# Reordering of the per-batch work on four engines in the routing phase (bias add, gate, expert weight transposes)

A Trainium2 kernel in raw Bass, reviewed for correctness before it was run.

## The reference

~~~python
import numpy as np
import jax
import jax.numpy as jnp
def _softmax(x, axis=-1):
    return jax.nn.softmax(x, axis=axis)
def _gelu(x):
    return jax.nn.gelu(x, approximate=True)
def _silu(x):
    return jax.nn.silu(x)
def _sigmoid(x):
    return jax.nn.sigmoid(x)
def _layernorm(x, axis=-1, eps=1e-05):
    m = jnp.mean(x, axis=axis, keepdims=True)
    v = jnp.var(x, axis=axis, keepdims=True)
    return (x - m) / jnp.sqrt(v + eps)
def _scatter_add(tgt, idx, src, axis=0):
    return tgt.at[idx].add(src)
def _segment_sum(src, seg, n):
    return jax.ops.segment_sum(src, seg, n)
kernel_name = 'mk_decoder_preln_d1_seqx_r4_6b45a3'
def setup_inputs(seed: int=0):
    np.random.seed(seed)
    _w = jnp.asarray
    def _rec_inputs():
        import jax
        import jax.numpy as jnp
        _rk = jax.random.key(seed)
        x = -0.0002928 + 1 * jax.random.normal(jax.random.fold_in(_rk, 1), (8, 512, 256), jnp.float32)
        _lenS = 512 - jax.random.randint(jax.random.fold_in(_rk, 7), (8,), 0, max(1, 512 // 4) + 1, jnp.int32)
        _lenS2 = 512 - jax.random.randint(jax.random.fold_in(_rk, 8), (8,), 0, max(1, 512 // 4) + 1, jnp.int32)
        _ctx_1024P = jax.random.normal(jax.random.fold_in(_rk, 11), (8, 16, 256), jnp.float32)
        _ctx_1024c = jax.random.dirichlet(jax.random.fold_in(_rk, 511), 0.3 * jnp.ones((16,), jnp.float32), (8, 512))
        _ctx_1024t = jnp.einsum('bsk,bkd->bsd', _ctx_1024c, _ctx_1024P)
        _ctx_1024t = _ctx_1024t * jax.lax.rsqrt(jnp.mean(jnp.square(_ctx_1024t)) + 1e-12) * 0.953939
        ctx_1024 = -1.39393e-06 + 0.999914 * (_ctx_1024t + 0.3 * jax.random.normal(jax.random.fold_in(_rk, 611), (8, 512, 256), jnp.float32))
        _validS = jnp.arange(512)[None, :] < _lenS[:, None]
        _validS2 = jnp.arange(512)[None, :] < _lenS2[:, None]
        _causal = jnp.tril(jnp.ones((512, 512), dtype=bool))
        mask_Bx1xSxS2_ik1 = jnp.where(jnp.broadcast_to(_validS2[:, None, None, :], (8, 1, 512, 512)), 1, 0).astype(jnp.int32)
        return (x, ctx_1024, mask_Bx1xSxS2_ik1)
    x, ctx_1024, mask_Bx1xSxS2_ik1 = _rec_inputs()
    def _L0_attn_setup():
        import jax, jax.numpy as jnp
        import numpy as np
        B, S, E = (4, 512, 256)
        HIDDEN = 256
        HEADS = 16
        key = jax.random.key(seed)
        k0, k1, k2, k3, k4 = jax.random.split(key, 5)
        inputs = jax.random.normal(k0, (B, S, E), dtype=jnp.float32)
        W_qkv = jax.random.normal(k1, (E, 3 * HIDDEN), dtype=jnp.float32) * 0.02
        b_qkv = jnp.zeros((3 * HIDDEN,), dtype=jnp.float32)
        W_out = jax.random.normal(k2, (HIDDEN, HIDDEN), dtype=jnp.float32) * 0.02
        b_out = jnp.zeros((HIDDEN,), dtype=jnp.float32)
        return {'inputs': inputs, 'W_qkv': W_qkv, 'b_qkv': b_qkv, 'W_out': W_out, 'b_out': b_out}
    _L0_attn_all = _L0_attn_setup()
    _L0_attn_in = {k: v for k, v in _L0_attn_all.items() if k in ('W_qkv', 'b_qkv', 'W_out', 'b_out')}
    del _L0_attn_all
    def _L0_xattn_setup():
        import jax, jax.numpy as jnp
        import numpy as np
        B, S, E, H = (2, 512, 256, 16)
        D = E // H
        key = jax.random.key(seed)
        ks = jax.random.split(key, 14)
        inp = {'query': jax.random.normal(ks[0], (B, S, E), jnp.float32), 'key': jax.random.normal(ks[1], (B, S, E), jnp.float32), 'value': jax.random.normal(ks[2], (B, S, E), jnp.float32), 'adj': jax.random.normal(ks[3], (S, S), jnp.float32), 'mask': jax.random.randint(ks[4], (B, 1, S, S), 0, 2, jnp.int32)}
        sc = 1.0 / np.sqrt(E)
        inp['Wq'] = jax.random.normal(ks[5], (E, E), jnp.float32) * sc
        inp['bq'] = jax.random.normal(ks[6], (E,), jnp.float32) * sc
        inp['Wk'] = jax.random.normal(ks[7], (E, E), jnp.float32) * sc
        inp['bk'] = jax.random.normal(ks[8], (E,), jnp.float32) * sc
        inp['Wv'] = jax.random.normal(ks[9], (E, E), jnp.float32) * sc
        inp['bv'] = jax.random.normal(ks[10], (E,), jnp.float32) * sc
        inp['Wo'] = jax.random.normal(ks[11], (E, E), jnp.float32) * sc
        inp['bo'] = jax.random.normal(ks[12], (E,), jnp.float32) * sc
        return inp
    _L0_xattn_all = _L0_xattn_setup()
    _L0_xattn_in = {k: v for k, v in _L0_xattn_all.items() if k in ('adj', 'Wq', 'bq', 'Wk', 'bk', 'Wv', 'bv', 'Wo', 'bo')}
    del _L0_xattn_all
    def _L0_ffn_setup():
        import jax, jax.numpy as jnp
        import numpy as np
        E = 8
        TOP_K = 2
        ROUTE_SCALE = 1.0
        ALPHA = 1.702
        LIMIT = 7.0
        D = 256
        F = 256
        B, S = (2, 256)
        def swiglu(h):
            g = jnp.minimum(h[..., ::2], LIMIT)
            l = jnp.clip(h[..., 1::2], -LIMIT, LIMIT)
            return g * jax.nn.sigmoid(ALPHA * g) * (l + 1.0)
        if __name__ == '__main__':
            out = reference(**setup_inputs())
            print(out.shape, out.dtype)
        key = jax.random.key(seed)
        ks = jax.random.split(key, 16)
        sd = 1.0 / np.sqrt(D)
        sf = 1.0 / np.sqrt(F)
        return {'x': jax.random.normal(ks[0], (B, S, D), jnp.float32), 'gate_w': jax.random.normal(ks[1], (E, D), jnp.float32) * sd, 'gate_b': jax.random.normal(ks[2], (E,), jnp.float32) * 0.01, 'w1': jax.random.normal(ks[3], (E, 2 * F, D), jnp.float32) * sd, 'b1': jax.random.normal(ks[4], (E, 2 * F), jnp.float32) * 0.01, 'w3': jax.random.normal(ks[5], (E, 2 * F, D), jnp.float32) * sd, 'b3': jax.random.normal(ks[6], (E, 2 * F), jnp.float32) * 0.01, 'w2': jax.random.normal(ks[7], (E, D, F), jnp.float32) * sf, 'b2': jax.random.normal(ks[8], (E, D), jnp.float32) * 0.01, 'sw1': jax.random.normal(ks[9], (2 * F, D), jnp.float32) * sd, 'sb1': jax.random.normal(ks[10], (2 * F,), jnp.float32) * 0.01, 'sw3': jax.random.normal(ks[11], (2 * F, D), jnp.float32) * sd, 'sb3': jax.random.normal(ks[12], (2 * F,), jnp.float32) * 0.01, 'sw2': jax.random.normal(ks[13], (D, F), jnp.float32) * sf, 'sb2': jax.random.normal(ks[14], (D,), jnp.float32) * 0.01}
    _L0_ffn_all = _L0_ffn_setup()
    _L0_ffn_in = {k: v for k, v in _L0_ffn_all.items() if k in ('gate_w', 'gate_b', 'w1', 'b1', 'w3', 'b3', 'w2', 'b2', 'sw1', 'sb1', 'sw3', 'sb3', 'sw2', 'sb2')}
    del _L0_ffn_all
    return {'x': x, 'ctx_1024': ctx_1024, 'mask_Bx1xSxS2_ik1': mask_Bx1xSxS2_ik1, 'L0_attn_W_qkv': _L0_attn_in['W_qkv'], 'L0_attn_b_qkv': _L0_attn_in['b_qkv'], 'L0_attn_W_out': _L0_attn_in['W_out'], 'L0_attn_b_out': _L0_attn_in['b_out'], 'L0_xattn_adj': _L0_xattn_in['adj'], 'L0_xattn_Wq': _L0_xattn_in['Wq'], 'L0_xattn_bq': _L0_xattn_in['bq'], 'L0_xattn_Wk': _L0_xattn_in['Wk'], 'L0_xattn_bk': _L0_xattn_in['bk'], 'L0_xattn_Wv': _L0_xattn_in['Wv'], 'L0_xattn_bv': _L0_xattn_in['bv'], 'L0_xattn_Wo': _L0_xattn_in['Wo'], 'L0_xattn_bo': _L0_xattn_in['bo'], 'L0_ffn_gate_w': _L0_ffn_in['gate_w'], 'L0_ffn_gate_b': _L0_ffn_in['gate_b'], 'L0_ffn_w1': _L0_ffn_in['w1'], 'L0_ffn_b1': _L0_ffn_in['b1'], 'L0_ffn_w3': _L0_ffn_in['w3'], 'L0_ffn_b3': _L0_ffn_in['b3'], 'L0_ffn_w2': _L0_ffn_in['w2'], 'L0_ffn_b2': _L0_ffn_in['b2'], 'L0_ffn_sw1': _L0_ffn_in['sw1'], 'L0_ffn_sb1': _L0_ffn_in['sb1'], 'L0_ffn_sw3': _L0_ffn_in['sw3'], 'L0_ffn_sb3': _L0_ffn_in['sb3'], 'L0_ffn_sw2': _L0_ffn_in['sw2'], 'L0_ffn_sb2': _L0_ffn_in['sb2']}
def reference(x, ctx_1024, mask_Bx1xSxS2_ik1, L0_attn_W_qkv, L0_attn_b_qkv, L0_attn_W_out, L0_attn_b_out, L0_xattn_adj, L0_xattn_Wq, L0_xattn_bq, L0_xattn_Wk, L0_xattn_bk, L0_xattn_Wv, L0_xattn_bv, L0_xattn_Wo, L0_xattn_bo, L0_ffn_gate_w, L0_ffn_gate_b, L0_ffn_w1, L0_ffn_b1, L0_ffn_w3, L0_ffn_b3, L0_ffn_w2, L0_ffn_b2, L0_ffn_sw1, L0_ffn_sb1, L0_ffn_sw3, L0_ffn_sb3, L0_ffn_sw2, L0_ffn_sb2):
    import jax
    import jax.numpy as jnp
    def _L0_attn_ref(inputs, W_qkv, b_qkv, W_out, b_out):
        import jax, jax.numpy as jnp
        import numpy as np
        B, S, E = (4, 512, 256)
        HIDDEN = 256
        HEADS = 16
        Bv, Sv, Ev = inputs.shape
        x = inputs @ W_qkv + b_qkv
        x = x.reshape(Bv, HEADS, Sv, -1)
        q, k, v = jnp.split(x, 3, axis=-1)
        scale = (2 * HIDDEN) ** (-0.5)
        qk = jnp.einsum('bhse,bhte->bhst', q, k) * scale
        mask = jnp.triu(jnp.full((Sv, Sv), -jnp.inf, dtype=qk.dtype), k=1)
        attn = jax.nn.softmax(qk + mask, axis=-1)
        sa = jnp.einsum('bhst,bhte->bhse', attn, v).reshape(Bv, Sv, -1)
        return sa @ W_out + b_out
    def _L0_xattn_ref(query, key, value, adj, mask, Wq, bq, Wk, bk, Wv, bv, Wo, bo):
        import jax, jax.numpy as jnp
        import numpy as np
        B, S, E, H = (2, 512, 256, 16)
        D = E // H
        b, s, _ = query.shape
        def heads(x, W, bias):
            y = jnp.einsum('bse,ef->bsf', x, W.T) + bias
            return y.reshape(b, s, H, D).transpose(0, 2, 1, 3)
        Q = heads(query, Wq, bq)
        K = heads(key, Wk, bk)
        V = heads(value, Wv, bv)
        scores = jnp.einsum('bhqd,bhkd->bhqk', Q, K) / jnp.sqrt(jnp.float32(D))
        scores = scores + adj[None, None, :, :]
        scores = jnp.where(mask == 0, jnp.float32(-jnp.inf), scores)
        weights = jax.nn.softmax(scores, axis=-1)
        out = jnp.einsum('bhqk,bhkd->bhqd', weights, V)
        out = out.transpose(0, 2, 1, 3).reshape(b, s, E)
        return jnp.einsum('bse,ef->bsf', out, Wo.T) + bo
    def _L0_ffn_ref(x, gate_w, gate_b, w1, b1, w3, b3, w2, b2, sw1, sb1, sw3, sb3, sw2, sb2):
        import jax, jax.numpy as jnp
        import numpy as np
        E = 8
        TOP_K = 2
        ROUTE_SCALE = 1.0
        ALPHA = 1.702
        LIMIT = 7.0
        D = 256
        F = 256
        B, S = (2, 256)
        def swiglu(h):
            g = jnp.minimum(h[..., ::2], LIMIT)
            l = jnp.clip(h[..., 1::2], -LIMIT, LIMIT)
            return g * jax.nn.sigmoid(ALPHA * g) * (l + 1.0)
        if __name__ == '__main__':
            out = reference(**setup_inputs())
            print(out.shape, out.dtype)
        inp_shape = x.shape
        xt = x.reshape(-1, D)
        logits = xt @ gate_w.T
        scores = jax.nn.softmax(logits.astype(jnp.float32), axis=-1)
        biased = scores + gate_b.astype(jnp.float32)
        idx = jax.lax.top_k(biased, TOP_K)[1]
        weights = (jnp.take_along_axis(scores, idx, axis=-1) * ROUTE_SCALE).astype(x.dtype)
        cw = jnp.sum(jax.nn.one_hot(idx, E, dtype=x.dtype) * weights[..., None], axis=1)
        h1 = jnp.einsum('td,efd->etf', xt, w1) + b1[:, None, :]
        h3 = jnp.einsum('td,efd->etf', xt, w3) + b3[:, None, :]
        a = swiglu(h1 * h3)
        y = jnp.einsum('etf,edf->etd', a, w2) + b2[:, None, :]
        routed = jnp.einsum('te,etd->td', cw, y)
        sh = swiglu((xt @ sw1.T + sb1) * (xt @ sw3.T + sb3))
        shared = sh @ sw2.T + sb2
        return (routed + shared).reshape(inp_shape)
    x = x + _L0_attn_ref(_layernorm(x, axis=-1), L0_attn_W_qkv, L0_attn_b_qkv, L0_attn_W_out, L0_attn_b_out)
    x = x + _L0_xattn_ref(_layernorm(x, axis=-1), ctx_1024, ctx_1024, L0_xattn_adj, mask_Bx1xSxS2_ik1, L0_xattn_Wq, L0_xattn_bq, L0_xattn_Wk, L0_xattn_bk, L0_xattn_Wv, L0_xattn_bv, L0_xattn_Wo, L0_xattn_bo)
    x = x + _L0_ffn_ref(_layernorm(x, axis=-1), L0_ffn_gate_w, L0_ffn_gate_b, L0_ffn_w1, L0_ffn_b1, L0_ffn_w3, L0_ffn_b3, L0_ffn_w2, L0_ffn_b2, L0_ffn_sw1, L0_ffn_sb1, L0_ffn_sw3, L0_ffn_sb3, L0_ffn_sw2, L0_ffn_sb2)
    return x
_drawn_inputs = setup_inputs
def setup_inputs(seed=0):
    import zlib
    import numpy as np
    out = dict(_drawn_inputs(seed))
    spreads = {'L0_attn_b_qkv': (0.0, 0.438), 'L0_attn_b_out': (0.0, 0.1)}
    factors = {'L0_attn_W_qkv': 3.048,
     'L0_xattn_bk': 8.0,
     'L0_ffn_b1': 8.0,
     'L0_ffn_b3': 8.0,
     'L0_ffn_b2': 8.0,
     'L0_ffn_sb1': 7.106,
     'L0_ffn_sb3': 7.401,
     'L0_ffn_sb2': 8.0}
    for name, (base, spread) in spreads.items():
        noise = np.random.default_rng([zlib.crc32(name.encode()), seed]).standard_normal(out[name].shape)
        drawn = base * np.exp(spread * noise) if base else spread * noise
        out[name] = jnp.asarray(drawn.astype(out[name].dtype))
    for name, factor in factors.items():
        out[name] = (out[name] * factor).astype(out[name].dtype)
    return out
~~~

## The kernel before

This version passed the check below.

Parts that the change does not touch are left out, as marked.

~~~python
from contextlib import ExitStack
import concourse.bass as bass
from concourse import mybir
ALU = mybir.AluOpType
ACT = mybir.ActivationFunctionType
F32 = mybir.dt.float32
BF16 = mybir.dt.bfloat16
I32 = mybir.dt.int32
U32 = mybir.dt.uint32
AX_X = mybir.AxisListType.X
P = 128
B, S, D = 8, 512, 256
HEADS, HD = 16, 16
TT = S // P
DK = D // P
NE = 8
TOPK = 2
NX = NE + 1
FF = 256
MF = FF // P
ROUTED = -(-((TOPK * B * S + NE * (P - 1)) // P) // TT) * TT
NTILES = B * TT + ROUTED
ROW = D + 4
QUAD = 4
NQUAD = HEADS // QUAD
UNITS = HEADS * TT
NPART = 3
Q_SLOTS = (0, 1, 2, 0, 0, 1)
K_SLOTS = (2, 1, 0, 0, 1, 0)
NS = len(Q_SLOTS)
STACK_DMAS = 1 + NS - NPART
EPS = 1e-5
FILL = -1e30
HUGE = 3e38
class Scope:
# ... lines 36 to 38 left out
    def sb(self, name, shape, dt=F32):
        return self.ctx.enter_context(self.nc.sbuf_tensor(f"{self.tag}_{name}", shape, dt))
    def ps(self, name, shape, dt=F32):
        return self.ctx.enter_context(self.nc.psum_tensor(f"{self.tag}_{name}", shape, dt))
    def sem(self, name):
        self.sems.append(self.nc.alloc_semaphore(name=f"{self.tag}_{name}"))
# ... lines 45 to 174 left out
def project_self(nc, w, k, scratch):
    with ExitStack() as c:
# ... lines 177 to 190 left out
        with nc.Block() as block:
# ... lines 192 to 209 left out
            def norm(dve, b):
# ... lines 211 to 214 left out
                norm_apply(nc, dve, lambda t: x[:, t], lambda t: xn[:, t], mv, sd, rstd, sd_done, rstd_done, xn_done, b)
            def add_bias(dve, b):
                for t in range(TT):
                    dve.wait_ge(acc_done, b * TT + t + 1)
# ... lines 219 to 223 left out
            def _(dve):
                norm(dve, 0)
                def batch(b):
                    norm(dve, b + 1)
                    add_bias(dve, b)
                over_batches(dve, batch, B - 1)
                add_bias(dve, B - 1)
            @block.scalar
            def _(act):
                def batch(b):
                    norm_sqrt(nc, act, k, mv, sd, mv_done, sd_done, b)
                    for c_ in range(DK):
                        act.wait_ge(turned, b + 1)
                        if c_ == 0:
                            act.wait_ge(acc_done, b * TT)
                        nc.scalar.copy(xnT[:, c_], tp[:, c_]).then_inc(xnT_done, 1)
                over_batches(act, batch)
            @block.tensor
# ... lines 242 to 263 left out
def split_self(nc, w, k, scratch):
    with ExitStack() as c:
        s = Scope(nc, c, "ss")
        G = 2
        GH = HEADS // G
# ... lines 269 to 278 left out
        U = 2 * G
        with nc.Block() as block:
# ... lines 281 to 319 left out
            def _(act):
                def batch(b):
                    for u in range(U):
                        act.wait_ge(turned, b * U + u + 1)
                        act.wait_ge(stored[u], b * 16)
                        nc.scalar.copy(parts[:, u, place(u % 2, 0)], tp[:, u]).then_inc(hi_done, 1)
                        act.wait_ge(rest_done, b * U + u + 1)
                        nc.scalar.copy(parts[:, u, place(u % 2, 1)], rest[:, u]).then_inc(mid_done, 1)
                over_batches(act, batch)
            @block.vector
# ... lines 330 to 349 left out
def attention(nc, w, k, scratch, cross):
    with ExitStack() as c:
        s = Scope(nc, c, "xa" if cross else "sa")
        NSC, NPT, NA, NP_, NM = 2, 4, 4, 8, UNITS
        TURN, COPY = 3, 4
        PV_AT = (7, 11, 15, 3)
# ... lines 356 to 379 left out
        q_in, k_in, v_in, o_out = ([s.sem(f"{n}{i}") for i in range(2)] for n in ("q_in", "k_in", "v_in", "o_out"))
        (ones_done, sc_done, neg_done, prob_done, turned, copied_d, copied_a, pv_done, oT_done, oturned, rsum_done,
         o_done) = (s.sem(n) for n in ("ones_done", "sc_done", "neg_done", "prob_done", "turned", "copied_d",
                                       "copied_a", "pv_done", "oT_done", "oturned", "rsum_done", "o_done"))
        QU = QUAD * TT
        def width(t):
            return S if cross else (t + 1) * P
        ON_DVE = (0, 3, 6) if cross else (0, 2, 4, 6)
# ... lines 388 to 392 left out
        def wait_copied(eng, b, j):
            for sem, dve_side in ((copied_d, True), (copied_a, False)):
                value = b * copied_by(UNITS - 1, dve_side) + copied_by(j, dve_side)
                if not isinstance(value, int) or value > 0:
# ... lines 397 to 409 left out
        with nc.Block() as block:
# ... lines 411 to 519 left out
            def dve_steps(dve, b, js, first):
                for j in js:
                    q, jj, t = j // QU, j % QU, j % TT
                    if j < UNITS:
                        W = width(t)
# ... lines 525 to 567 left out
            def copy_out(eng, copy, sem, b, i, first):
# ... lines 569 to 572 left out
                W = width(it)
                copy(pT[:, iq % 2, ih, it, 0:W // P].rearrange("p a s -> p (a s)"), ptp[:, i % NPT, 0:W]).then_inc(sem, 1)
            block.vector(steps(dve_steps))
            def act_steps(act, b, js, first):
                for j in js:
                    q, jj, t = j // QU, j % QU, j % TT
                    if j < UNITS:
                        W = width(t)
# ... lines 581 to 586 left out
                    if not (first and i < 0) and i < UNITS and not on_dve(i):
                        copy_out(act, nc.scalar.copy, copied_a, b, i, first)
                    if jj == 4 and not (first and q < 2) and q - 2 < NQUAD:
                        act.wait_ge(pv_done, b * NQUAD + q - 1)
                        if not (first and q < 3):
                            act.wait_ge(oturned, b * NQUAD + q - 2)
                        nc.scalar.copy(oT[:], acc[:]).then_inc(oT_done, 1)
            block.scalar(steps(act_steps))
        s.end()
def attention_causal(nc, w, k, scratch):
    with ExitStack() as c:
        s = Scope(nc, c, "sa")
        NSC, NST, DEPTH = 4, 2, NS * HD
        QU = QUAD * TT
        PV_AT, LAST = (2, 5, 8, 11), 4
        NC = 3
# ... lines 603 to 638 left out
        with nc.Block() as block:
# ... lines 640 to 822 left out
            def act_steps(act, b, js, first):
                for j in js:
                    q, jj = j // QU, j % QU
                    mq = lagging(q, 1, first)
                    if jj == 7 and mq is not None:
                        act.wait_ge(mp_done, b * NQUAD + mq + 1)
                        if not (first and mq == 0):
                            act.wait_ge(m_in, (b * NQUAD + mq) * (16 * NC))
                        nc.scalar.copy(mrow[:], misc[0:NC * QUAD]).then_inc(mrow_done, 1)
                    i = j - 2 * QU
                    if not (first and i < 0) and i < UNITS:
# ... lines 834 to 840 left out
                    if jj == 13 and pq is not None:
                        act.wait_ge(pv_done, b * NQUAD + pq + 1)
                        if not (first and pq == 0):
                            act.wait_ge(oturned, b * NQUAD + pq)
                        nc.scalar.copy(oT[:], acc[:]).then_inc(oT_done, 1)
            block.scalar(steps(act_steps))
        s.end()
# ... lines 848 to 856 left out
def project_cross(nc, w, k, scratch):
    with ExitStack() as c:
        s = Scope(nc, c, "pc")
        U = 4
        UNIT = ((1, 0), (1, 1), (0, 0), (0, 1))
# ... lines 862 to 879 left out
        with nc.Block() as block:
# ... lines 881 to 951 left out
            def _(act):
                def keep_turned(b, n, dst):
                    act.wait_ge(turned, b * 3 + n + 1)
                    for c_ in range(DK):
                        nc.scalar.copy(dst[:, c_], tp[:, c_]).then_inc(tp_free, 1)
                def full_and_hi(b, u):
                    which, g = UNIT[u]
# ... lines 959 to 962 left out
                    act.wait_ge(parts_out[u], b * 16)
                    nc.scalar.copy(parts[:, u, place(which, 0)], full[:, u]).then_inc(hi_done, 1)
                def mid(b, u):
                    act.wait_ge(rest_done, b * U + u + 1)
                    nc.scalar.copy(parts[:, u, place(UNIT[u][0], 1)], rest[:, u]).then_inc(mid_done, 1)
                def batch(b):
                    act.wait_ge(at_done, b * TT)
# ... lines 970 to 998 left out
                        dve.wait_ge(xb_done, b * TT + t + 1)
                        dve.wait_ge(x1_out, b * 16)
                        nc.vector.tensor_tensor(x1[:, t], at[:, t], x[:, t], ALU.add).then_inc(x1_done, 1)
                    dve.wait_ge(x1_done, b * TT + TT)
                    norm_stats(nc, dve, k, lambda t: x1[:, t], stats, mv, stats_done, mv_done, b)
                    dve.wait_ge(turned, b * 3)
                    norm_apply(nc, dve, lambda t: x1[:, t], lambda t: xn[:, t], mv, sd, rstd, sd_done, rstd_done,
                               xn_done, b)
                    split_rest(b, 0)
                    split_rest(b, 1)
                    split_lo(b, 0)
                    dve.wait_ge(v_out, b * 16)
                    for t in range(TT):
                        dve.wait_ge(vp_done, b * TT + (t | 1) + 1)
                        nc.vector.tensor_tensor(vv[:, t], vp[:, t], k["bv"][:], ALU.add).then_inc(v_done, 1)
                    split_lo(b, 1)
                    split_rest(b, 2)
                    split_rest(b, 3)
                    split_lo(b, 2)
                    split_lo(b, 3)
                over_batches(dve, batch)
        s.end()
def of_expert(a, e):
    n = len(a.shape)
    x = a[:, bass.ds(e, 1)]
    return x.rearrange({3: "p o f -> p (o f)", 4: "p o n f -> p (o n) f", 5: "p o n c f -> p (o n) c f"}[n])
def route(nc, w, k, scratch):
    with ExitStack() as c:
        s = Scope(nc, c, "rt")
        x, o, x2 = (s.sb(n, [P, TT, D]) for n in ("x", "o", "x2"))
        xn = s.sb("xn", [P, TT, ROW])
        zeros = s.sb("zeros", [P, TT, ROW])
        oT, xnT = (s.sb(n, [P, DK, S]) for n in ("oT", "xnT"))
        stats, mv, sd, rstd = (s.sb("stats", [P, TT, 6]), s.sb("mv", [P, TT, 2]), s.sb("sd", [P, TT]),
                               s.sb("rstd", [P, TT]))
        top, expg, shift, score, biased, above, s2_, s4_, pick, sel = (
            s.sb(n, [P, TT, NE]) for n in ("top", "expg", "shift", "score", "biased", "above", "s2", "s4", "pick",
                                           "sel"))
        c0, c1, c2 = (s.sb(n, [P, TT, 2 * NE]) for n in ("c0", "c1", "c2"))
        gmax, gsum, ginv, nabove = (s.sb(n, [P, TT]) for n in ("gmax", "gsum", "ginv", "nabove"))
        FO = 2 * FF // P
        raw13 = s.sb("raw13", [P, 2, FO, D])
        raw2 = s.sb("raw2", [P, DK, FF])
        tp, at, gp = s.ps("tp", [P, DK, S]), s.ps("at", [P, TT, D]), s.ps("gp", [P, S])
        NXP = 3
        xp = s.ps("xp", [P, NXP, S])
        G = 2 * DK + MF
        (x_in, o_in, x2_out, xn_out, zeros_out, ones_done, xb_done, o_turned, xn_turned, oT_done, xnT_done, at_done,
         x2_done, stats_done, mv_done, sd_done, rstd_done, xn_done, gate_done, exp_done, g_step, cw_done, zeroed,
         raw_in, small_in, w_turned, copied_a, copied_d) = (
            s.sem(n) for n in (
                "x_in", "o_in", "x2_out", "xn_out", "zeros_out", "ones_done", "xb_done", "o_turned", "xn_turned",
                "oT_done", "xnT_done", "at_done", "x2_done", "stats_done", "mv_done", "sd_done", "rstd_done",
                "xn_done", "gate_done", "exp_done", "g_step", "cw_done", "zeroed", "raw_in", "small_in",
                "w_turned", "copied_a", "copied_d"))
        GATE_STEPS = 16
        xs = scratch["xs"]
        def each_step(eng, step):
            step(0, True)
            with eng.Fori(1, B - 1) as b:
                step(b, True)
            step(B - 1, False)
        with nc.Block() as block:
            def load_weights(sp, e):
                def src(name):
                    if isinstance(e, int) and e == NE:
                        return w["s" + name].rearrange("(o a) -> o a", o=1) if len(w["s" + name].shape) == 1 else (
                            w["s" + name].rearrange("(o a) d -> o a d", o=1))
                    return w[name][bass.ds(e, 1)]
                for n, name in enumerate(("w1", "w3")):
                    sp.dma_start(raw13[:, n], src(name).rearrange("o (c p) d -> p (o c) d", p=P)).then_inc(raw_in, 16)
                sp.dma_start(raw2[:], src("w2").rearrange("o (c p) f -> p (o c) f", p=P)).then_inc(raw_in, 16)
                for dst, name in ((of_expert(k["b13"], e)[:, 0], "b1"), (of_expert(k["b13"], e)[:, 1], "b3"),
                                  (of_expert(k["b2"], e), "b2")):
                    sp.dma_start(dst, src(name).broadcast_to([P, dst.shape[1]])).then_inc(small_in, 16)
            @block.sync
            def _(sp):
                sp.dma_start(o[:], batch_rows(scratch["o"], 0)).then_inc(o_in, 16)
                sp.dma_start(x[:], batch_rows(scratch["x1"], 0)).then_inc(x_in, 16)
                load_weights(sp, NE)
                sp.wait_ge(ones_done, 2)
                for i in range(ROUTED // TT):
                    sp.dma_start(batch_rows(xs[B * S:NTILES * P], i, ROUTED // TT), zeros[:]).then_inc(zeros_out, 16)
                def step(b, more):
                    if more:
                        wait_apart(sp, k, o_turned, b + 1)
                        sp.dma_start(o[:], batch_rows(scratch["o"], b + 1)).then_inc(o_in, 16)
                        wait_apart(sp, k, x2_done, b * TT + TT)
                        sp.dma_start(x[:], batch_rows(scratch["x1"], b + 1)).then_inc(x_in, 16)
                    wait_apart(sp, k, w_turned, b * G + G)
                    load_weights(sp, b)
                each_step(sp, step)
                sp.wait_ge(zeros_out, 16 * (ROUTED // TT))
                sp.wait_ge(small_in, 16 * 3 * NX)
            @block.gpsimd
            def _(pool):
                nc.gpsimd.memset(zeros[:], 0.0).then_inc(ones_done, 1)
                nc.gpsimd.memset(xn[:], 1.0).then_inc(ones_done, 1)
                def sum_rows(b):
                    pool.wait_ge(x_in, b * 16 + 16)
                    for t in range(TT):
                        nc.gpsimd.tensor_tensor(x[:, t], x[:, t], k["bo"][:], ALU.add).then_inc(xb_done, 1)
                    wait_apart(pool, k, x2_done, b * TT + TT)
                    pool.dma_start(batch_rows(scratch["x2"], b), x2[:]).then_inc(x2_out, 16)
                def step(b, more):
                    wait_apart(pool, k, xn_done, b * TT + TT)
                    pool.dma_start(batch_rows(xs[0:B * S], b), xn[:]).then_inc(xn_out, 16)
                    if more:
                        sum_rows(b + 1)
                sum_rows(0)
                each_step(pool, step)
                for q in (x2_out, xn_out):
                    pool.wait_ge(q, 16 * B)
            @block.tensor
            def _(pe):
                def sum_rows(b, first=False):
                    pe.wait_ge(o_in, b * 16 + 16)
                    if not first:
                        pe.wait_ge(oT_done, b * DK)
                        pe.wait_ge(x2_done, b * TT)
                    turn_batch(nc, pe, k, tp, o, None, 0, o_turned)
                    pe.wait_ge(oT_done, b * DK + DK)
                    for t in range(TT):
                        for c_ in range(DK):
                            last = nc.tensor.matmul(at[:, t], oT[:, c_, t * P:(t + 1) * P], k["xw"][:, 3, c_],
                                                    start=c_ == 0, stop=c_ == DK - 1)
                        last.then_inc(at_done, 1)
                def turn_expert(m):
                    pe.wait_ge(raw_in, m * 48 + 48)
                    for g in range(G):
                        if not (isinstance(m, int) and m == 0 and g < NXP):
                            pe.wait_ge(copied_d if (g - NXP) % 2 == 0 else copied_a, m * (G // 2) + (g - NXP) // 2 + 1)
                        if g < 2 * DK:
                            blocks = [raw13[:, g // DK, i, (g % DK) * P:(g % DK + 1) * P] for i in range(FO)]
                        else:
                            blocks = [raw2[:, i, (g - 2 * DK) * P:(g - 2 * DK + 1) * P] for i in range(DK)]
                        for i, a in enumerate(blocks):
                            last = nc.tensor.transpose(xp[:, g % NXP, i * P:(i + 1) * P], a, k["ident"][:])
                        last.then_inc(w_turned, 1)
                def step(b, more):
                    if not (isinstance(b, int) and b == 0):
                        pe.wait_ge(xnT_done, b * DK)
                    if more:
                        sum_rows(b + 1)
                    for t in range(TT):
                        pe.wait_ge(xn_done, b * TT + t + 1)
                        if t == 0:
                            pe.wait_ge(oT_done, (b + 2) * DK if more else B * DK)
                        for c_ in range(DK):
                            last = nc.tensor.transpose(tp[:, c_, t * P:(t + 1) * P], xn[:, t, c_ * P:(c_ + 1) * P],
                                                       k["ident"][:])
                    last.then_inc(xn_turned, 1)
                    turn_expert(b + 1)
                    pe.wait_ge(xnT_done, b * DK + DK)
                    if not (isinstance(b, int) and b == 0):
                        pe.wait_ge(g_step, b * GATE_STEPS)
                    for t in range(TT):
                        for c_ in range(DK):
                            last = nc.tensor.matmul(gp[:, t * NE:(t + 1) * NE], xnT[:, c_, t * P:(t + 1) * P],
                                                    k["gateT"][:, c_], start=c_ == 0, stop=c_ == DK - 1)
                    last.then_inc(gate_done, 1)
                sum_rows(0, first=True)
                turn_expert(0)
                each_step(pe, step)
            def keep_weights(eng, copy, side, sem, m, e):
                for g in range(side, G, 2):
                    eng.wait_ge(w_turned, m * G + g + 1)
                    if g < 2 * DK:
                        copy(of_expert(k["w13"], e)[:, g // DK, g % DK], xp[:, g % NXP]).then_inc(sem, 1)
                    else:
                        copy(of_expert(k["w2"], e)[:, g - 2 * DK], xp[:, g % NXP, 0:D]).then_inc(sem, 1)
            @block.scalar
            def _(act):
                def keep_o(b, first=False):
                    act.wait_ge(o_turned, b + 1)
                    if not first:
                        act.wait_ge(at_done, b * TT)
                    for c_ in range(DK):
                        nc.scalar.copy(oT[:, c_], tp[:, c_]).then_inc(oT_done, 1)
                def step(b, more):
                    if more:
                        keep_o(b + 1)
                    norm_sqrt(nc, act, k, mv, sd, mv_done, sd_done, b)
                    act.wait_ge(xn_turned, b + 1)
                    if not (isinstance(b, int) and b == 0):
                        act.wait_ge(gate_done, b)
                    for c_ in range(DK):
                        nc.scalar.copy(xnT[:, c_], tp[:, c_]).then_inc(xnT_done, 1)
                    keep_weights(act, nc.scalar.copy, 1, copied_a, b + 1, b)
                    act.wait_ge(g_step, b * GATE_STEPS + 2)
                    nc.scalar.activation(expg[:], shift[:], ACT.Exp).then_inc(exp_done, 1)
                keep_o(0, first=True)
                keep_weights(act, nc.scalar.copy, 1, copied_a, 0, NE)
                each_step(act, step)
            @block.vector
            def _(dve):
                dve.wait_ge(ones_done, 2)
                for z in (c0, c1, c2):
                    nc.vector.memset(z[:], 0.0).then_inc(zeroed, 1)
                dve.wait_ge(zeroed, 3)
                def sum_rows(b, first=False):
                    for t in range(TT):
                        dve.wait_ge(at_done, b * TT + (t | 1) + 1)
                        dve.wait_ge(xb_done, b * TT + t + 1)
                        if not first:
                            dve.wait_ge(x2_out, b * 16)
                        nc.vector.tensor_tensor(x2[:, t], at[:, t], x[:, t], ALU.add).then_inc(x2_done, 1)
                def norm(b):
                    dve.wait_ge(x2_done, b * TT + TT)
                    norm_stats(nc, dve, k, lambda t: x2[:, t], stats, mv, stats_done, mv_done, b)
                    if not (isinstance(b, int) and b == 0):
                        dve.wait_ge(xn_out, b * 16)
                        dve.wait_ge(xn_turned, b)
                    norm_apply(nc, dve, lambda t: x2[:, t], lambda t: xn[:, t, 0:D], mv, sd, rstd, sd_done, rstd_done,
                               xn_done, b)
                def gate(b):
                    steps = [0]
                    def then(ins):
                        steps[0] += 1
                        ins.then_inc(g_step, 1)
                        wait_apart(dve, k, g_step, b * GATE_STEPS + steps[0])
                    def wide(a):
                        return a.rearrange("p (t o) -> p t o", o=1).broadcast_to([P, TT, NE])
                    dve.wait_ge(gate_done, b + 1)
                    logits = gp[:, 0:TT * NE].rearrange("p (t e) -> p t e", e=NE)
                    then(nc.vector.tensor_reduce(gmax[:], logits, AX_X, ALU.max))
                    then(nc.vector.tensor_tensor(shift[:], logits, wide(gmax[:]), ALU.subtract))
                    dve.wait_ge(exp_done, b + 1)
                    then(nc.vector.tensor_reduce(gsum[:], expg[:], AX_X, ALU.add))
                    then(nc.vector.reciprocal(ginv[:], gsum[:]))
                    then(nc.vector.tensor_tensor(score[:], expg[:], wide(ginv[:]), ALU.mult))
                    then(nc.vector.tensor_tensor(biased[:], score[:], k["gateb"][:].rearrange(
                        "p (o e) -> p o e", o=1).broadcast_to([P, TT, NE]), ALU.add))
                    for t in range(TT):
                        last = nc.vector.max(top[:, t], biased[:, t])
                    then(last)
                    second = top[:, :, 1:2].broadcast_to([P, TT, NE])
                    then(nc.vector.tensor_tensor(above[:], biased[:], second, ALU.is_gt))
                    then(nc.vector.tensor_tensor(c0[:, :, NE:], biased[:], second, ALU.is_equal))
                    then(nc.vector.tensor_reduce(nabove[:], above[:], AX_X, ALU.add))
                    then(nc.vector.tensor_tensor(c1[:, :, NE:], c0[:, :, NE:], c0[:, :, NE - 1:2 * NE - 1], ALU.add))
                    then(nc.vector.tensor_tensor(c2[:, :, NE:], c1[:, :, NE:], c1[:, :, NE - 2:2 * NE - 2], ALU.add))
                    then(nc.vector.tensor_tensor(s4_[:], c2[:, :, NE:], c2[:, :, NE - 4:2 * NE - 4], ALU.add))
                    then(nc.vector.tensor_tensor(s2_[:], s4_[:], wide(nabove[:]), ALU.add))
                    then(nc.vector.scalar_tensor_tensor(pick[:], s2_[:], 2.0, c0[:, :, NE:], ALU.is_le, ALU.mult))
                    mine = bass.ds(b * TT, TT)
                    then(nc.vector.tensor_tensor(sel[:], above[:], pick[:], ALU.add))
                    nc.vector.tensor_copy(k["sel"][:, mine], sel[:])
                    nc.vector.tensor_tensor(k["cw"][:, mine], sel[:], score[:], ALU.mult).then_inc(cw_done, 1)
                    assert steps[0] == GATE_STEPS
                def step(b, more):
                    norm(b)
                    if more:
                        sum_rows(b + 1)
                    keep_weights(dve, nc.vector.tensor_copy, 0, copied_d, b + 1, b)
                    gate(b)
                sum_rows(0, first=True)
                keep_weights(dve, nc.vector.tensor_copy, 0, copied_d, 0, NE)
                each_step(dve, step)
        s.end()
def experts_of(nc, engine, k, j):
    return nc.values_load_multi_w_load_instructions(
        k["eidx"][0:1, bass.ds(j * 4, 8)], engines=[engine], min_val=0, max_val=NE,
        skip_runtime_bounds_check_because="assign clamps each to 0..NE")[1]
def assign(nc, k):
    with ExitStack() as c:
        s = Scope(nc, c, "as")
        TB = B * TT
        tri, ones = s.sb("tri", [P, P]), s.sb("ones", [P, P])
        iota_i = s.sb("iota_i", [P, ROUTED], I32)
        iota, starts = s.sb("iota", [P, ROUTED]), s.sb("starts", [P, TB])
        ca, cb = s.sb("ca", [P, NE, 2 * TB]), s.sb("cb", [P, NE, 2 * TB])
        more, ntiles = s.sb("more", [P, NE, TB]), s.sb("ntiles", [P, NE])
        na, nb = s.sb("na", [P, 2 * NE]), s.sb("nb", [P, 2 * NE])
        base, slot, slotm, hit, hitw = (s.sb(n, [P, TB, NE]) for n in ("base", "slot", "slotm", "hit", "hitw"))
        two, total = s.sb("two", [P, 2, TB]), s.sb("total", [P, TB])
        ended, ef = s.sb("ended", [P, ROUTED, NE]), s.sb("ef", [P, NTILES + 8])
        pre, tot = s.ps("pre", [P, S]), s.ps("tot", [P, S])
        made, tri_done, counted, step = (s.sem(n) for n in ("made", "tri_done", "counted", "step"))
        with nc.Block() as block:
            @block.gpsimd
            def _(pool):
                nc.gpsimd.memset(tri[:], 1.0).then_inc(made, 1)
                pool.wait_ge(made, 1)
                nc.gpsimd.affine_select(out=tri[:], in_=tri[:], compare_op=ALU.is_gt, fill=0.0, base=0,
                                        pattern=[[1, P]], channel_multiplier=-1).then_inc(tri_done, 1)
                nc.gpsimd.memset(ones[:], 1.0).then_inc(tri_done, 1)
                nc.gpsimd.iota(iota_i[:], pattern=[[1, ROUTED]], base=0, channel_multiplier=0).then_inc(tri_done, 1)
            @block.tensor
            def _(pe):
                pe.wait_ge(tri_done, 2)
                sel = k["sel"][:].rearrange("p t e -> p (t e)")
                nc.tensor.matmul(pre[:, 0:TB * NE], tri[:], sel, start=True, stop=True)
                nc.tensor.matmul(tot[:, 0:TB * NE], ones[:], sel, start=True, stop=True).then_inc(counted, 1)
            @block.vector
            def _(dve):
                n = [0]
                def then(ins):
                    n[0] += 1
                    ins.then_inc(step, 1)
                    dve.wait_ge(step, n[0])
                def over_t(a):
                    return a.rearrange("p (o e) -> p o e", o=1).broadcast_to([P, TB, NE])
                for z in (ca, cb, na, nb):
                    then(nc.vector.memset(z[:], 0.0))
                dve.wait_ge(tri_done, 3)
                then(nc.vector.tensor_copy(iota[:], iota_i[:]))
                then(nc.vector.tensor_scalar(starts[:], iota[:, 0:TB], float(P), None, ALU.mult))
                dve.wait_ge(counted, 1)
                then(nc.vector.tensor_copy(ca[:, :, TB:], tot[:, 0:TB * NE].rearrange("p (t e) -> p e t", e=NE)))
                a, b_, d = ca, cb, 1
                while d < TB:
                    then(nc.vector.tensor_tensor(b_[:, :, TB:], a[:, :, TB:], a[:, :, TB - d:2 * TB - d], ALU.add))
                    a, b_, d = b_, a, 2 * d
                count = a[:, :, 2 * TB - 1:2 * TB].broadcast_to([P, NE, TB])
                then(nc.vector.tensor_tensor(more[:], count, starts[:].rearrange("p (o t) -> p o t", o=1).broadcast_to(
                    [P, NE, TB]), ALU.is_gt))
                then(nc.vector.tensor_reduce(ntiles[:], more[:], AX_X, ALU.add))
                then(nc.vector.tensor_copy(na[:, NE:], ntiles[:]))
                f, g_, d = na, nb, 1
                while d < NE:
                    then(nc.vector.tensor_tensor(g_[:, NE:], f[:, NE:], f[:, NE - d:2 * NE - d], ALU.add))
                    f, g_, d = g_, f, 2 * d
                before = a[:, :, TB - 1:2 * TB - 1].rearrange("p e t -> p t e")
                then(nc.vector.scalar_tensor_tensor(base[:], over_t(f[:, NE - 1:2 * NE - 1]), float(P), before,
                                                    ALU.mult, ALU.add))
                then(nc.vector.tensor_tensor(slot[:], pre[:, 0:TB * NE].rearrange("p (t e) -> p t e", e=NE), base[:], ALU.add))
                then(nc.vector.scalar_tensor_tensor(slotm[:], slot[:], float(B * S), k["sel"][:], ALU.add, ALU.mult))
                then(nc.vector.tensor_reduce(two[:, 1], slotm[:], AX_X, ALU.max))
                then(nc.vector.tensor_reduce(total[:], slotm[:], AX_X, ALU.add))
                then(nc.vector.tensor_tensor(two[:, 0], total[:], two[:, 1], ALU.subtract))
                then(nc.vector.tensor_copy(k["slots"][:], two[:]))
                for i in range(2):
                    then(nc.vector.tensor_tensor(hit[:], slotm[:], two[:, i].rearrange("p (t o) -> p t o", o=1).broadcast_to(
                        [P, TB, NE]), ALU.is_equal))
                    then(nc.vector.tensor_tensor(hitw[:], hit[:], k["cw"][:], ALU.mult))
                    then(nc.vector.tensor_reduce(k["cw2"][:, i], hitw[:], AX_X, ALU.add))
                then(nc.vector.tensor_tensor(ended[:], iota[:].rearrange("p (i o) -> p i o", o=1).broadcast_to([P, ROUTED, NE]),
                                             f[:, NE:].rearrange("p (o e) -> p o e", o=1).broadcast_to([P, ROUTED, NE]),
                                             ALU.is_ge))
                then(nc.vector.memset(ef[:], float(NE)))
                mine = slice(4 + TB, 4 + NTILES)
                then(nc.vector.tensor_reduce(ef[:, mine], ended[:], AX_X, ALU.add))
                then(nc.vector.tensor_scalar(ef[:, mine], ef[:, mine], float(NE - 1), None, ALU.min))
                then(nc.vector.tensor_copy(k["eidx"][:], ef[:]))
        s.end()
def experts(nc, k, scratch):
    ALPHA, LIMIT = 1.702, 7.0
    R = 4
    UP, GATE, DOWN, STORE = 1, 2, 4, 9
    with ExitStack() as c:
        s = Scope(nc, c, "ex")
        xg = s.sb("xg", [P, R, ROW])
        xgT = s.sb("xgT", [P, R, DK, P])
# ... lines 1353 to 1370 left out
        GROUPS = NTILES // R
        SHARED = B * TT // R
# ... lines 1373 to 1390 left out
        with nc.Block() as block:
# ... lines 1392 to 1476 left out
            def _(act):
                def step(j, q, es):
                    here, gate, down = (back(j, q, n) for n in (0, GATE, DOWN))
                    if here:
                        jj, qq, i = here
                        act.wait_ge(xturned, i + 1)
                        wait_if(act, h_done, i - R + 1)
                        nc.scalar.copy(xgT[:, qq].rearrange("p c s -> p (c s)"), xtp[:, 0:D]).then_inc(xgT_done, 1)
                    if down:
                        jj, qq, i = down
                        act.wait_ge(aturned, i + 1)
                        wait_if(act, y_done, i - R + 1)
                        nc.scalar.copy(aT[:, qq].rearrange("p c s -> p (c s)"), atp[:, 0:FF]).then_inc(aT_done, 1)
                    if gate:
                        jj, qq, i = gate
                        act.wait_ge(g_done, i + 1)
                        wait_if(act, gs_done, i - 1)
# ... lines 1494 to 1496 left out
            def _(dve):
                def step(j, q, es):
                    up, gate, down = back(j, q, UP), back(j, q, GATE), back(j, q, DOWN)
                    if gate:
                        jj, qq, i = gate
                        dve.wait_ge(cwc_done, i + 1)
                        dve.wait_ge(sg_done, i + 1)
# ... lines 1504 to 1599 left out
def decoder_layer(nc, w, out):
    def dram(name, shape, dt=F32):
        return nc.dram_tensor(name, shape, dt).ap()
# ... lines 1603 to 1631 left out
_INS = {
# ... lines 1633 to 1640 left out
def kernel(**inputs):
# ... lines 1642 to 1647 left out
    for name, short in _INS.items():
        a = _np.ascontiguousarray(inputs[name])
        arrays[f"in_{name}_dram"] = a
        w[short] = nc.dram_tensor(f"in_{name}_dram", a.shape, _mybir.dt.from_np(a.dtype), kind="ExternalInput").ap()
    out = nc.dram_tensor("out_dram", (B, S, D), F32, kind="ExternalOutput").ap()
# ... lines 1653 to 1656 left out
~~~

## The change

The routing phase handles one batch per trip and also transposes one expert's weights in that trip. The change takes the gate off the weight transposes' path: TensorE issues the gate matmuls before `turn_expert(b + 1)`, and ScalarE and VectorE do the exponential and the gate before their `keep_weights` copies. On GpSimd the old `sum_rows` is split into `add_bias` and `store_x2`, so that the output bias for batch b+1 is added before the engine waits for batch b's normalised rows. The arithmetic and the semaphore totals stay the same.

~~~diff
--- before.py
+++ after.py
@@ -1093,20 +1093,24 @@
             @block.gpsimd
             def _(pool):
                 nc.gpsimd.memset(zeros[:], 0.0).then_inc(ones_done, 1)
                 nc.gpsimd.memset(xn[:], 1.0).then_inc(ones_done, 1)
-                def sum_rows(b):
+                def add_bias(b):
                     pool.wait_ge(x_in, b * 16 + 16)
                     for t in range(TT):
                         nc.gpsimd.tensor_tensor(x[:, t], x[:, t], k["bo"][:], ALU.add).then_inc(xb_done, 1)
+                def store_x2(b):
                     wait_apart(pool, k, x2_done, b * TT + TT)
                     pool.dma_start(batch_rows(scratch["x2"], b), x2[:]).then_inc(x2_out, 16)
                 def step(b, more):
+                    if more:
+                        add_bias(b + 1)
                     wait_apart(pool, k, xn_done, b * TT + TT)
                     pool.dma_start(batch_rows(xs[0:B * S], b), xn[:]).then_inc(xn_out, 16)
                     if more:
-                        sum_rows(b + 1)
-                sum_rows(0)
+                        store_x2(b + 1)
+                add_bias(0)
+                store_x2(0)
                 each_step(pool, step)
                 for q in (x2_out, xn_out):
                     pool.wait_ge(q, 16 * B)
             @block.tensor
@@ -1147,17 +1151,17 @@
                         for c_ in range(DK):
                             last = nc.tensor.transpose(tp[:, c_, t * P:(t + 1) * P], xn[:, t, c_ * P:(c_ + 1) * P],
                                                        k["ident"][:])
                     last.then_inc(xn_turned, 1)
-                    turn_expert(b + 1)
                     pe.wait_ge(xnT_done, b * DK + DK)
                     if not (isinstance(b, int) and b == 0):
                         pe.wait_ge(g_step, b * GATE_STEPS)
                     for t in range(TT):
                         for c_ in range(DK):
                             last = nc.tensor.matmul(gp[:, t * NE:(t + 1) * NE], xnT[:, c_, t * P:(t + 1) * P],
                                                     k["gateT"][:, c_], start=c_ == 0, stop=c_ == DK - 1)
                     last.then_inc(gate_done, 1)
+                    turn_expert(b + 1)
                 sum_rows(0, first=True)
                 turn_expert(0)
                 each_step(pe, step)
             def keep_weights(eng, copy, side, sem, m, e):
@@ -1183,11 +1187,11 @@
                     if not (isinstance(b, int) and b == 0):
                         act.wait_ge(gate_done, b)
                     for c_ in range(DK):
                         nc.scalar.copy(xnT[:, c_], tp[:, c_]).then_inc(xnT_done, 1)
-                    keep_weights(act, nc.scalar.copy, 1, copied_a, b + 1, b)
                     act.wait_ge(g_step, b * GATE_STEPS + 2)
                     nc.scalar.activation(expg[:], shift[:], ACT.Exp).then_inc(exp_done, 1)
+                    keep_weights(act, nc.scalar.copy, 1, copied_a, b + 1, b)
                 keep_o(0, first=True)
                 keep_weights(act, nc.scalar.copy, 1, copied_a, 0, NE)
                 each_step(act, step)
             @block.vector
@@ -1249,10 +1253,10 @@
                 def step(b, more):
                     norm(b)
                     if more:
                         sum_rows(b + 1)
+                    gate(b)
                     keep_weights(dve, nc.vector.tensor_copy, 0, copied_d, b + 1, b)
-                    gate(b)
                 sum_rows(0, first=True)
                 keep_weights(dve, nc.vector.tensor_copy, 0, copied_d, 0, NE)
                 each_step(dve, step)
         s.end()
~~~

## The check

The check is the build for the chip, then a run in the instruction-level simulator with its race detector on. The run must end, and the outputs must be finite and agree with the reference within bounds. The ways it can end:

A. it passes
B. a data race: two accesses to the same memory (SBUF, PSUM or DRAM) that nothing orders, a PSUM bank conflict among them
C. a semaphore race: a wait that different increments can meet, or an increment or clear that is not ordered with a wait and can change what the wait sees
D. deadlock or hang: instructions wait on each other for ever, whether the build finds the cycle, the simulator stops, or the run times out
E. NaN or inf turns up in an output or on the way
F. wrong values: finite, but they differ from the reference by more than the check allows
G. a read of memory that was never written or still holds another tile's data, or an access out of bounds
H. the build refuses the kernel: no space, an operand or instruction that the hardware rules do not allow, or a check of the builder such as low-precision accumulation
I. the chip stops the program with an error

## The review, before the run

The change moves whole blocks within four in-order engine streams. The main risk is a cycle of waits. Next come hazards that the old order covered by accident.

**Cycle of waits, step b.** TensorE's gate matmuls need `xnT_done` at (b+1)·DK. ScalarE supplies that right after `xn_turned`, before anything that moved. They also need `g_step` at 16b, which gate(b-1) reached in the previous trip.
- VectorE's gate(b) needs `gate_done` b+1, now issued ahead of the transposes, and `exp_done` b+1.
- ScalarE's exponential needs `g_step` 16b+2, the second gate step. VectorE reaches that without waiting for any weight copy.
- All three engines then arrive at the weights in the same order. Had only some of them moved, TensorE could wait in `turn_expert` for copies queued behind a gate that lacked its matmuls. All three moved, so that cycle is absent.

**Weight ring.** G = 6 and NXP = 3, so each side makes three copies per expert.
- For m ≥ 1, g=0 waits `copied_a` 3m-1, g=1 waits `copied_d` 3m and g=2 waits `copied_a` 3m. These are the previous expert's g=3, 4 and 5.
- Then g=3 waits `copied_d` 3m+1, g=4 waits `copied_a` 3m+1 and g=5 waits `copied_d` 3m+2.
- Each wait names the last reader of its xp slot, so the order against the gate does not matter.

**Raw weights.** `turn_expert(b + 1)` needs `raw_in` 48(b+2), from `load_weights(sp, b)`. SP issues that load after `w_turned` 6(b+1), which `turn_expert(b)` reached in step b-1. No wait there depends on step b's gate.

**GpSimd, the least trusted place.** `add_bias(b + 1)` writes x in place without first waiting for `xn_done` of batch b.
- Its guard is `pool.wait_ge(x_in, b * 16 + 16)`. That x load is issued only after `wait_apart(sp, k, x2_done, b * TT + TT)`, so VectorE's read of the old x comes first by way of the DMA.
- The wait is not a new dependency cycle. x2 of batch b was finished in VectorE's previous trip.
- Only one x load is in flight: the next needs `x2_done` of batch b+1, which needs this `xb_done`. The Trainium skill's page "DMA: Bandwidth & Descriptors" warns of two transfers filling one count; that cannot happen here.
- `store_x2(b + 1)` keeps its place after the xn store. `sum_rows(b+1)` on VectorE waits `x2_out` 16(b+1), from a store issued one trip earlier.

**Other buffers, found safe.**
- tp: step b+1 starts with `xnT_done` at (b+1)·DK, and the xn transposes wait `oT_done` (b+2)·DK.
- gp: rewritten only after `g_step` 16b, read only after `gate_done` b+1.
- xnT: rewritten only after ScalarE's `gate_done` wait.
- expg and shift: `g_step` and `exp_done` order both directions.
- PSUM: tp 2, at 2, gp 1 and xp 3 make eight separate banks. VectorE reading gp while TensorE writes xp touches different banks, so the collision rule in the skill's "PSUM" page is kept.

**Trip counts.** Step 0, the loop over 1..6 and step 7 give batches 0..7 on every engine. `add_bias` and `store_x2` each run for 0..7. The final `16 * B` waits still match, and `g_step` still advances 16 per trip.

**End of the block.** ScalarE and VectorE now finish on weight copies whose last increments nobody waits for. The old version already ended VectorE on the `cw_done` write, which nobody waits for. `assign` then read `k["sel"]` from TensorE, and that passed. The block boundary must therefore order unfinished engine work. The same boundary covers the xp reads and the w13/w2 writes.

**Numerics, shapes, build.** No operand, shape, dtype or address expression changes. The ScalarE functions keep their relative order: square root, copies, exponential, with copies moved to the other side. `wait_apart` is not shown, but it is used in the same manner as before.

Chances: A 94%, B 2%, C 1%, D 1%, E 0.3%, F 0.7%, G 0.4%, H 0.5%, I 0.1%.
Forecast: A.

## The result

The version failed with a data race.

~~~text
RaceCondition: Single-core race (core 0)
WRITE(rt_x2) without proper synchronization with prior op READ(rt_x2) which is DVE instruction #2959, but this WRITE is only synchronized with DVE instructions through #2958.
Prior Instruction I-8796 : DVE TensorScalarPtr wait:S[rt_rstd_done]>=1 out=[dt.float32@rt_xn_set:[[1040, 128], [1, 256]]] in=[dt.float32@rt_x2_set:[[1024, 128], [1, 256]], dt.float32@rt_mv_set:[[8, 128], [1, 1]], dt.float32@rt_rstd_set:[[4, 128], [1, 1]]] op0=AluOpType.subtract reverse0=False op1=AluOpType.mult reverse1=False apply_transpose=False is_tensor_scalar_addr=False is_scalar_tensor_tensor=False is_tensor_tensor_scan=False negate_second_output=False  update:S[rt_xn_done]++1
Current Instruction I-8803 : DVE TensorTensor wait:S[rt_x2_out]>=16 out=[dt.float32@rt_x2_set:[[1024, 128], [1, 256]]] in=[dt.float32@rt_at_set:[[1024, 128], [1, 256]], dt.float32@rt_x_set:[[1024, 128], [1, 256]]] op=AluOpType.add  update:S[rt_x2_done]++1
~~~

## The repair

A later version passed the same check. Against the failing version:

~~~diff
--- before.py
+++ after.py
@@ -1198,20 +1198,21 @@
             def _(dve):
                 dve.wait_ge(ones_done, 2)
                 for z in (c0, c1, c2):
                     nc.vector.memset(z[:], 0.0).then_inc(zeroed, 1)
                 dve.wait_ge(zeroed, 3)
                 def sum_rows(b, first=False):
                     for t in range(TT):
                         dve.wait_ge(at_done, b * TT + (t | 1) + 1)
                         dve.wait_ge(xb_done, b * TT + t + 1)
-                        if not first:
+                        if not first and t == 0:
                             dve.wait_ge(x2_out, b * 16)
+                            dve.wait_ge(xn_done, b * TT)
                         nc.vector.tensor_tensor(x2[:, t], at[:, t], x[:, t], ALU.add).then_inc(x2_done, 1)
                 def norm(b):
                     dve.wait_ge(x2_done, b * TT + TT)
                     norm_stats(nc, dve, k, lambda t: x2[:, t], stats, mv, stats_done, mv_done, b)
                     if not (isinstance(b, int) and b == 0):
                         dve.wait_ge(xn_out, b * 16)
                         dve.wait_ge(xn_turned, b)
                     norm_apply(nc, dve, lambda t: x2[:, t], lambda t: xn[:, t, 0:D], mv, sd, rstd, sd_done, rstd_done,
                                xn_done, b)
~~~

## Why

**The fault.** In `sum_rows`, VectorE overwrites x2:

`nc.vector.tensor_tensor(x2[:, t], at[:, t], x[:, t], ALU.add).then_inc(x2_done, 1)`

In `step`, the instructions just before are `norm(b)`, whose `norm_apply` reads the previous batch's x2 and writes xn. Both run on VectorE. After the change, no semaphore that `sum_rows(b + 1)` waits for shows that those reads have finished.

**What ordered them before.** GpSimd's step first waited for `xn_done` at `b * TT + TT`. It then stored xn and called its own `sum_rows(b + 1)`, whose additions raise `xb_done`. So VectorE's `dve.wait_ge(xb_done, b * TT + t + 1)` also carried the news that batch b had been normalised, and thus that its x2 reads were over. The change puts `add_bias(b + 1)` ahead of that wait. `xb_done` keeps its counts, but no longer carries batch b's `xn_done`.

**The other waits do not fill the gap.** For `sum_rows(b + 1)` called in step b:
- `at_done` comes from TensorE's output projection. TensorE waited for `o_in`, `oT_done` and `x2_done` at (b+1)·TT, which is the writes of batch b's x2 and not the later reads. ScalarE's `keep_o(b + 1)` stands before `norm_sqrt` in its step.
- `xb_done` now follows from `x_in`. That load was issued after `x2_done`, again the writes.
- `x2_out` at 16(b+1) counts the stores of batches 0 to b. The last of them was issued one trip earlier, or before the loop for batch 0. It covers the DMA's read of x2, not VectorE's.

**The message.** The current instruction waits for `S[rt_x2_out]>=16`, and `b * 16` gives 16 for b = 1. So this is `sum_rows(1)`, called from `step(0, True)`. The prior instruction writes `rt_xn_set`, reads `rt_x2_set`, waits for `rt_rstd_done` and raises `rt_xn_done`, which makes it a `norm_apply` instruction. With a threshold of 1 it fits batch 0. The write is "only synchronized with DVE instructions through #2958", one short of the reader, #2959. A likely reading is that #2958 is the instruction that raised `rstd_done`, the last VectorE event known to be complete. The lines of `norm_apply` are left out, so neither that nor the exact t is settled.

**The repair.** The line that removes the fault is `dve.wait_ge(xn_done, b * TT)`. For `sum_rows(1)` it demands 4 increments, which are all four of batch 0's rows. In general it demands those of every earlier batch. It cannot block for ever, because the increments come from instructions earlier in VectorE's own stream. It is a true ordering of the write after the reads, stated where the buffer is reused, so it does not merely silence the check.

The narrowing to `t == 0` has nothing to do with the cure. The threshold `b * 16` is the same for every t, and VectorE's stream is in order, so one wait before the first row serves the other three.

**What is unrelated.** The moves of `turn_expert`, of the gate and of both `keep_weights` calls stay in the version that passed, and so does the early `add_bias`. Only the lost ordering on x2 had to be replaced. Moving `add_bias(b + 1)` back behind GpSimd's `xn_done` wait should also restore the order, at the price of the overlap (not run).

## On a chip

Harm on a chip is not shown: these are earlier reads and a later write on one in-order engine. The Trainium skill's page "VectorE: DVE Perf Modes" reports stale data for a same-engine read after a write with no semaphore, and gives no measurement for a write after a read. So the checker's objection is certain, and damage on silicon is open.

## The review in hindsight

The review came within one step. It named the lost wait: "`add_bias(b + 1)` writes x in place without first waiting for `xn_done` of batch b." It then asked what that did to x, the buffer that the moved code writes, and whether it closed a cycle of waits. It did not ask who relied on `xb_done` arriving after `xn_done`.

For x2 it wrote: "`sum_rows(b+1)` on VectorE waits `x2_out` 16(b+1), from a store issued one trip earlier." That closes the DMA's read and leaves out a reader on VectorE itself, `norm_apply`, through `lambda t: x2[:, t]`. x2 is also missing from the list of other buffers.

The printed code shows that order on VectorE alone is not taken as enough, at least between a write and a later read: `norm` waits for VectorE's own `x2_done`, `then` in `gate` waits for its own `g_step`, and the memsets are followed by `dve.wait_ge(zeroed, 3)`. Tracing the three waits of `sum_rows` back to their sources, and looking for `xn_done` among them, would have shown the gap before any run.

The check of the wait cycle, the weight ring and the trip counts is borne out: those moves passed in the repaired version.

## What to carry to other kernels

When a producer is moved ahead of a wait, list everything that consumers of its semaphore learned through that wait, including for buffers that the moved code never touches. For each buffer that is overwritten, name every reader, those on the writing engine included, and find the semaphore, explicit drain or block boundary that orders each one. A write that follows a read on the same engine still needs such a path or an explicit drain for the race detector, and a direct wait at the point of reuse does not depend on what another engine happened to wait for first.
